# A change to a kernel

A Trainium2 kernel in raw Bass. Each change is traced through the code before it is run; then its result is given, and at the end why.

## The inputs

From the reference program:

~~~python
kernel_name = 'mk_seq_preln_d2_jaxref_r8_10a7f3'
~~~

The reference program's inputs, by name, type and shape:

~~~text
L0_attn_x: float32 [4, 512, 256]
L0_attn_Wq: float32 [256, 256]
L0_attn_Wk: float32 [256, 256]
L0_attn_Wv: float32 [256, 256]
L0_attn_Wo: float32 [256, 256]
L0_ffn_W_up: float32 [1024, 256]
L0_ffn_W_gate: float32 [1024, 256]
L0_ffn_W_down: float32 [256, 1024]
L1_attn_w_qkv: float32 [768, 256]
L1_attn_b_qkv: float32 [768]
L1_attn_w_out: float32 [256, 256]
L1_attn_b_out: float32 [256]
L1_ffn_gate_w: float32 [16, 256]
L1_ffn_gate_b: float32 [16]
L1_ffn_w1_shared: float32 [256, 176]
L1_ffn_w2_shared: float32 [176, 256]
L1_ffn_w3_shared: float32 [256, 176]
L1_ffn_w1_routed: float32 [16, 256, 176]
L1_ffn_w2_routed: float32 [16, 176, 256]
L1_ffn_w3_routed: float32 [16, 256, 176]
~~~

## The kernel

This version passes the check below. Parts that the changes do not touch are left out, as marked.

~~~python
# ... lines 1 to 4 stand in the diff
ACT = mybir.ActivationFunctionType
F32 = mybir.dt.float32
F32R = mybir.dt.float32r
BF16 = mybir.dt.bfloat16
X = mybir.AxisListType.X
P = 128
D = 256
KH = D // P
B, T = 4, 512
TJ = T // P
NTOK = B * T
# ... lines 16 to 21 left out
NE, EH = 16, 176
HID = NE * EH
TOP_K = 4
PAIR = 2 * P
NPAIRS = 1 + HID // PAIR
GROUP = 16
# ... lines 28 to 30 left out
LOGIT_PAD = 20
# ... lines 32 to 35 left out
V_BANK = 2
WO_BANK = (4, 5, 0, 1)
HALF = T // 2
ROUTER_PARTS = 7
ROUTER_PAIR = 1
LN0_AGGR = 3
LAG = 2
T_BANK, PO_BANK = 6, 7
LOGIT_BANK = PO_BANK
# ... lines 45 to 70 left out
UNITS = [x for x in ORDER if x[0] in ("score", "scoreT")]
TURNS = [x for x in ORDER if x[0].startswith("turn")]
TURN_READS = {"turn_k": 2, "turn_q": 1, "turn_shifted_q": 1, "turn_out": 1}
N_TURN_READS = sum(TURN_READS[k] for k, _, _ in TURNS)
# ... lines 75 to 84 stand in the diff
def unit_slot(unit):
    return UNITS.index(unit) % 3
def load_expert_step(sp, wstage, u, slot, w1, w3, w2, done):
# ... lines 88 to 95 stand in the diff
        def sem(name):
            return ctx.enter_context(nc.semaphore(name))
        ps = ctx.enter_context(nc.psum_tensor("ps", [P, 8, 512], F32))
        wq0 = sb("wq0", [P, 2, KH, 3 * D], F32R)
        wo0s = sb("wo0s", [P, 2, KH, D], F32R)
        wq1 = sb("wq1", [P, 2, KH, 3 * D], F32R)
        wo1s = sb("wo1s", [P, 2, KH, D], F32R)
        gws = sb("gws", [P, 2, KH, NE], F32R)
        tup = sb("tup", [P, KH, FF], F32R)
        tgate = sb("tgate", [P, KH, FF], F32R)
        tdown = sb("tdown", [P, FM, D], F32R)
# ... lines 107 to 111 left out
        tnhalf = sb("tnhalf", [P, 3])
        tsgd = sb("tsgd", [P, 1])
# ... lines 114 to 121 stand in the diff
        epsc = sb("epsc", [P, TJ])
        halfc = sb("halfc", [P, TJ])
        xin = sb("xin", [P, TJ, D])
        xres = sb("xres", [P, TJ, D])
        xn = sb("xn", [P, TJ, D])
        xt = sb("xt", [P, 2, KH, T], F32R)
        xt0 = sb("xt0", [P, 2, KH, T], F32R)
        vh = sb("vh", [P, TJ, NH, 32])
        ka = sb("ka", [P, 4, T], F32R)
        kb = sb("kb", [P, 4, T], F32R)
# ... lines 132 to 138 stand in the diff
        vareps = sb("vareps", [P, 2, TJ])
        rstd = sb("rstd", [P, 2, TJ])
        negm = sb("negm", [P, 2, TJ, 2])
        zinv = sb("zinv", [P, TJ, 4])
        nm1 = sb("nm1", [P, TJ])
# ... lines 144 to 160 stand in the diff
        ptr = big[:, 4096:8192].rearrange("p (l m t) -> p l m t", l=2, m=TJ)
        q1 = qv[:, 0:2 * T].rearrange("p (a t) -> p a t", a=2)
# ... lines 163 to 167 left out
        def by_tokens(bank):
            return ps[:, bank].rearrange("p (k t) -> p k t", k=KH)
# ... lines 170 to 172 left out
        split = sem("split")
# ... lines 174 to 191 left out
        xt_lo = sem("xt_lo")
# ... lines 193 to 236 left out
        out1_psum = sem("out1_psum")
        bias_added = sem("bias_added")
# ... lines 239 to 253 stand in the diff
        def staged(n):
            rows, cols = loads[n].shape
            c = rows // P
            return stage[:, n % 2, 0:c * cols].rearrange("p (c n) -> p c n", c=c)
# ... lines 258 to 260 left out
        def _(sp):
            def load_weights(n):
                sp.dma_start(staged(n), loads[n].rearrange("(c p) n -> p c n", p=P)).then_inc(
                    w_loaded[n % 2], 16)
            sp.dma_start(xin[:], x[0:T, :].rearrange("(j p) n -> p j n", p=P)).then_inc(x_loaded, 16)
            load_weights(0)
            load_weights(1)
            sp.dma_start(bqk[:], bqk1).then_inc(bias_loaded, 16)
            sp.dma_start(bv[:], bv1).then_inc(bias_loaded, 16)
            sp.dma_start(bo[:], bo1.to_broadcast([P, D])).then_inc(bias_loaded, 16)
            sp.dma_start(gb[:], gate_b.to_broadcast([P, NE])).then_inc(bias_loaded, 16)
            sp.wait_ge(qkv0_split, 2)
            load_weights(2)
            for n in range(3, len(loads)):
                sp.wait_ge(split_end, n - 2)
                load_weights(n)
            def batch(b, more):
                x3_rows = x3_d[bass.ts(b, T), :].rearrange("(j p) n -> p j n", p=P)
                if more:
                    x_rows = x[bass.ts(b + 1, T), :].rearrange("(j p) n -> p j n", p=P)
                    sp.wait_ge(x1_ready, b * TJ + TJ)
                    sp.dma_start(xin[:], x_rows).then_inc(x_loaded, 16)
                sp.wait_ge(x3_ready, b * TJ + TJ)
                sp.dma_start(x3_rows, xres[:]).then_inc(x3_stored, 16)
            with sp.Fori(0, B - 1) as b:
                batch(b, True)
# ... lines 287 to 294 stand in the diff
            def rstd_of(count, k):
                for g in range(2):
                    tiles = slice(2 * g, 2 * g + 2)
                    pool.wait_ge(aggr_done[k], TJ * count - 2 + 2 * g)
                    pool.tensor_tensor(vareps[:, k, tiles], mv[:, k, tiles, 1], epsc[:, tiles], ALU.add)\
# ... lines 300 to 303 left out
            pool.memset(ident[:], 0.0).then_inc(const_zero, 1)
# ... lines 305 to 310 left out
            for m in (ident, identb):
                pool.affine_select(out=m[:], in_=m[:], compare_op=ALU.not_equal, fill=1.0, base=0,
                                   pattern=[[-1, P]], channel_multiplier=1).then_inc(consts, 1)
            pool.affine_select(out=mask_q[:], in_=mask_q[:], compare_op=ALU.is_ge, fill=NEG, base=0,
                               pattern=[[-1, P]], channel_multiplier=1).then_inc(consts, 1)
            pool.affine_select(out=mask_k[:], in_=mask_k[:], compare_op=ALU.is_ge, fill=NEG, base=0,
                               pattern=[[1, P]], channel_multiplier=-1).then_inc(consts, 1)
# ... lines 318 to 358 left out
            def rest(b, more):
# ... lines 360 to 369 left out
                pool.tensor_tensor(xres[:], xres[:], bo[:].rearrange("p (a n) -> p a n", a=1).to_broadcast([P, TJ, D]),
                                   ALU.add).then_inc(bias_added, 1)
                if more:
                    pool.wait_ge(ctx_psum, b * 2 + 2)
                    pool.tensor_tensor(pfence[:], epsc[:, 0:1], epsc[:, 0:1], ALU.add)
# ... lines 375 to 377 left out
            prepare_weights()
            pool.wait_ge(bias_loaded, 64)
# ... lines 380 to 385 stand in the diff
                dve.bn_stats(stats[:, k, j], src[:, j]).then_inc(stats_done[k], 1)
            def aggregate(count, k, tiles):
                dve.wait_ge(stats_done[k], TJ * count - TJ + tiles[-1] + 1)
                dve.memset(fence[:], 0.0)
                for j in tiles:
                    dve.bn_aggr(mv[:, k, j], stats[:, k, j]).then_inc(aggr_done[k], 1)
            def normalised(count, k, src):
                for j in range(TJ):
                    if j % 2 == 0:
                        dve.wait_ge(rstd_done[k], 2 * count - 1 + j // 2)
                    dve.tensor_scalar(xn[:, j], src[:, j], mv[:, k, j, 0:1], rstd[:, k, j:j + 1],
                                      ALU.subtract, ALU.mult).then_inc(xn_ready[k], 1)
# ... lines 398 to 424 left out
            def attention(b, first):
                for event in ORDER:
# ... lines 427 to 434 left out
                    elif kind == "score":
# ... lines 436 to 438 left out
                        dve.tensor_reduce(negm[:, p % 2, u], ps[:, 2 * s:2 * s + 2, 0:P * (u + 1)], X, ALU.max,
                                          negate=True).then_inc(max_done, 1)
                        if u == TJ - 1:
# ... lines 442 to 445 left out
                            dve.tensor_tensor(qkt[:, :, 2 * p:2 * p + 2, AUX + 1], negm[:, p % 2],
                                              aux.bitcast(F32), ALU.subtract).then_inc(m_ready, 1)
                        if first and (p, u) in TERNARY_AT:
                            k = TERNARY_AT.index((p, u))
                            w = (tup, tgate, tdown)[k]
                            dve.wait_ge(below_done, k + 1)
                            dve.scalar_tensor_tensor(w[:, :, :].rearrange("p c n -> p (c n)"), stage[:, (UP + k) % 2],
# ... lines 453 to 459 stand in the diff
                        rows = ps[:, T_BANK].rearrange("p (j h c) -> p j h c", j=TJ, h=4)
                        dve.reciprocal(zinv[:], rows[:, :, :, HD]).then_inc(zinv_done, 1)
                        dve.wait_ge(zinv_done, b * 4 + g + 1)
                        dve.tensor_tensor(xn[:, :, 4 * HD * g:4 * HD * (g + 1)].rearrange("p j (h c) -> p j h c", h=4),
                                          rows[:, :, :, 0:HD],
                                          zinv[:].rearrange("p j (h a) -> p j h a", a=1).to_broadcast([P, TJ, 4, HD]),
                                          ALU.mult).then_inc(turn_read, 1)
# ... lines 467 to 471 left out
                for j in range(TJ):
                    dve.wait_ge(attn_psum, b * TJ + j + 1)
                    dve.tensor_tensor(xres[:, j], ps[:, WO_BANK[j], 0:D], xin[:, j], ALU.add).then_inc(x1_ready, 1)
                    if j:
                        tile_statistics(b, 1, j - 1, x1_ready)
            def feed_forward(b, more):
                for m in range(FM):
# ... lines 479 to 483 left out
                    dve.tensor_tensor(hid[:, r], ps[:, 2 * r + 1], gated[:, r], ALU.mult).then_inc(hid_done, 1)
# ... lines 485 to 502 left out
            def second_attention(b):
# ... lines 504 to 531 left out
                for g in range(2):
                    for c in range(2):
                        dve.wait_ge(pt1_hi, b * 4 + 2 * g + c + 1)
                        at = (slice(None), slice(2 * c, 2 * c + 2), slice(HALF * g, HALF * (g + 1)))
                        dve.tensor_tensor(ptr[:, 1][at], by_tokens(4 + 2 * g + c), ptr[:, 0][at].bitcast(F32),
                                          ALU.subtract).then_inc(pt1_lo, 1)
                for g in range(2):
                    dve.wait_ge(ctx_hi, b * 4 + 2 * g + 2)
                    for kh in range(KH):
                        dve.scalar_tensor_tensor(xt[:, 1, kh, HALF * g:HALF * (g + 1)], by_tokens(g)[:, kh],
                                                 bv[:, kh:kh + 1], xt[:, 0, kh, HALF * g:HALF * (g + 1)].bitcast(F32),
                                                 ALU.add, ALU.subtract).then_inc(ctx_lo, 1)
                for j in range(TJ):
# ... lines 545 to 547 left out
                    dve.tensor_tensor(xres[:, j], ps[:, 4 + j, 0:D], xres[:, j], ALU.add).then_inc(x3_ready, 1)
                    if j:
                        tile_statistics(b, 3, j - 1, x3_ready)
# ... lines 551 to 592 stand in the diff
                for g in range(2):
                    low_tokens(b, XT_LN1, g)
# ... lines 595 to 616 left out
            dve.tensor_tensor(wq0[:, 1], staged(0), wq0[:, 0].bitcast(F32), ALU.subtract).then_inc(qkv0_split, 1)
# ... lines 618 to 621 left out
            dve.wait_ge(bias_loaded, 64)
            with dve.Fori(0, B - 1) as b:
# ... lines 624 to 631 stand in the diff
                act.wait_ge(xt_psum, b * 2 * NXT + 2 * t + kh + 1)
                act.activation(xt[:, 0, kh], ps[:, XT_BANK[t] + kh], ACT.Copy).then_inc(xt_hi, 1)
            def high_tokens(b, t, g):
                at = slice(HALF * g, HALF * (g + 1))
                act.wait_ge(xt_psum, b * 2 * NXT + 2 * t + g + 1)
                act.activation(xt[:, 0, :, at], by_tokens(XT_BANK[t] + g), ACT.Copy).then_inc(xt_hi, 1)
            def high_halves0(b):
                for g in range(2):
                    at = slice(HALF * g, HALF * (g + 1))
                    act.wait_ge(xt0_psum, b * 2 + g + 1)
                    act.activation(xt0[:, 0, :, at], by_tokens(XT0_BANK + g), ACT.Copy).then_inc(xt0_hi, 1)
            def high_heads(b):
                for j in range(TJ):
                    act.wait_ge(qk_psum, b * TJ + j + 1)
                    bank = ps[:, j].rearrange("p (h a c) -> p h a c", h=2 * NH, a=1)
                    act.activation(qkt[:, j, 0:NH, 0:AUX].rearrange("p h (a c) -> p h a c", c=HD)[:, :, 0:3:2],
                                   bank[:, 0:NH].to_broadcast([P, NH, 2, HD]), ACT.Copy).then_inc(qk_hi, 1)
                    act.activation(qkt[:, j, NH:2 * NH, 0:AUX].rearrange("p h (a c) -> p h a c", c=HD)[:, :, 0:2],
                                   bank[:, NH:2 * NH].to_broadcast([P, NH, 2, HD]), ACT.Copy).then_inc(qk_hi, 1)
            def copy_values0(b):
                for g in range(2):
                    act.wait_ge(v_psum, b * 2 + g + 1)
                    act.activation(vh[:, 2 * g:2 * g + 2, :, 0:HD],
# ... lines 655 to 666 stand in the diff
                for event in ORDER:
                    kind, p, u = event
                    if kind in ("turn_k", "turn_q", "turn_shifted_q"):
                        if kind == "turn_k":
# ... lines 671 to 673 left out
                        elif kind == "turn_q":
# ... lines 675 to 682 left out
                        rows = P // 2 if kind == "turn_k" else P
                        act.activation(to, ps[0:rows, T_BANK], ACT.Copy).then_inc(turn_read, 1)
# ... lines 685 to 768 left out
            def keep_norm3(b):
                act.wait_ge(xt_lo, b * 2 * NXT + 2 * NXT)
                act.dma_start(xt4[:, bass.ts(b, 2 * KH)].bitcast(F32), xt[:].rearrange("p l k t -> p (l k) t").bitcast(F32))\
                    .then_inc(kept, 16)
                act.wait_ge(logits_psum, b + 1)
                act.activation(elog[0:NE], ps[0:NE, LOGIT_BANK], ACT.Exp, scale=-1.0).then_inc(elog_done, 1)
            loaded(act, 0)
            act.activation(wq0[:, 0], staged(0), ACT.Copy).then_inc(qkv0_split, 1)
# ... lines 777 to 780 left out
            act.wait_ge(bias_loaded, 64)
            with act.Fori(0, B - 1) as b:
# ... lines 783 to 790 stand in the diff
                for j in range(TJ):
                    mm = pe.transpose(ps[:, bank + kh, P * j:P * (j + 1)], src[:, j, P * kh:P * (kh + 1)], ident[:])
                mm.then_inc(xt_psum, 1)
            def turn_norm(bank, done, ready, count):
                for j in range(TJ):
                    pe.wait_ge(ready, count + j + 1)
                    for kh in range(KH):
                        mm = pe.transpose(by_tokens(bank + j // 2)[:, kh, P * (j % 2):P * (j % 2 + 1)],
                                          xn[:, j, P * kh:P * (kh + 1)], ident[:])
                    if j % 2:
                        mm.then_inc(done, 1)
            def halves_ready(b, t):
                for kh in range(KH):
                    pe.wait_ge(xt_lo, b * 2 * NXT + 2 * t + kh + 1)
            def product(out, left, right, start=True, stop=True):
                terms = [(l, r, kh) for kh in range(KH) for l, r in ((0, 0), (1, 0), (0, 1))]
                for n, (l, r, kh) in enumerate(terms):
                    mm = pe.matmul(out, left(l, kh), right(r, kh), start=start and n == 0,
# ... lines 809 to 826 left out
            def turn_probs(b):
                pe.wait_ge(probs_ready, b + 1)
                for j in range(TJ):
                    mm = pe.transpose(ps[0:NE, PO_BANK, P * j:P * (j + 1)], probs[:, j], ident[:])
                mm.then_inc(probt_psum, 1)
            def turn_norm3(b):
                turn_norm(XT_BANK[XT_LN3], xt_psum, xn_ready[1], b * 12 + 2 * TJ)
            def attention(b, first):
# ... lines 835 to 838 left out
                for event in ORDER:
# ... lines 840 to 856 left out
                    elif kind in ("score", "scoreT"):
# ... lines 858 to 867 left out
                        for h, keys in enumerate((ka, kb)):
                            if kind == "score":
# ... lines 870 to 872 left out
                                mm = pe.matmul(ps[:, 2 * s + h, d:d + P], identb[:], mask_q[:],
                                               start=False, stop=True)
                            else:
# ... lines 876 to 878 left out
                                mm = pe.matmul(ps[:, 2 * s + h, 0:P], identb[:], mask_k[:],
                                               start=False, stop=True)
                        mm.then_inc(scored if kind == "score" else scored_t, 1)
                    elif kind == "value":
# ... lines 883 to 885 left out
                        if n == 0 and not first:
                            pe.wait_ge(route, (b - 1) * N_ROUTE + 1)
                        if p % 2 == 0 and u == 0 and p:
                            pe.wait_ge(out_copied, b * 4 + p // 2)
                        for h in range(2):
                            at = 32 * (2 * (p % 2) + h)
                            mm = pe.matmul(ps[at:at + 32, PO_BANK, P * u:T], vh[:, u, 2 * p + h],
# ... lines 893 to 899 stand in the diff
                        pe.wait_ge(turn_read, b * N_TURN_READS + turn_reads(("turn_out", 1, 0)))
                        turn_half(XT_BANK[XT_Z], 0, xn)
                if not first:
                    turn_probs(b - 1)
# ... lines 904 to 906 left out
                for kh in range(KH):
                    pe.wait_ge(xt_lo, b * 2 * NXT + 2 * XT_Z + kh + 1)
                    for j in range(TJ):
                        for l, r in ((0, 0), (1, 0), (0, 1)):
                            mm = pe.matmul(ps[:, WO_BANK[j], 0:D], x_tile(j)(l, kh), wo0s[:, r, kh],
                                           start=kh == 0 and l == 0 and r == 0, stop=kh == 1 and r == 1)
                        if kh == 1:
                            mm.then_inc(attn_psum, 1)
                if not first:
                    pe.wait_ge(probt_ready, b)
# ... lines 917 to 943 left out
            def second_attention(b, more):
# ... lines 945 to 957 left out
                for j in range(TJ):
                    product(ps[:, j], lambda part, kh: qk1[:, part, kh, P * j:P * (j + 1)],
                            lambda part, kh: qk1[:, part, 2 + kh]).then_inc(s1_psum, 1)
                values(2)
                values(3)
                for j in range(TJ):
# ... lines 964 to 966 left out
                    for i in range(TJ):
                        mm = pe.transpose(by_tokens(4 + 2 * (j // 2) + i // 2)[:, i % 2, P * (j % 2):P * (j % 2 + 1)],
                                          p1[:, j, P * i:P * (i + 1)], ident[:])
                    mm.then_inc(pt1_psum, 1)
                for g in range(2):
                    pe.wait_ge(pt1_lo, b * TJ + 2 * g + 2)
                    for hh in range(KH):
                        at = slice(HALF * g, HALF * (g + 1))
                        for i in range(TJ):
                            for l, r in ((0, 0), (1, 0), (0, 1)):
                                mm = pe.matmul(by_tokens(g)[:, hh], v1[:, l, i, P * hh:P * (hh + 1)], ptr[:, r, i, at],
                                               start=i == 0 and l == 0 and r == 0, stop=i == TJ - 1 and r == 1)
                        if hh == KH - 1:
                            mm.then_inc(ctx_psum, 1)
                pe.wait_ge(split_end, 3)
                for j in range(TJ):
# ... lines 983 to 989 stand in the diff
                    .then_inc(logits_psum, 1)
            def turn_logits(b):
                pe.wait_ge(elog_done, b + 1)
                for j in range(TJ):
                    mm = pe.transpose(ps[:, LOGIT_BANK, P * j:P * (j + 1)], elog[:, P * j:P * (j + 1)], ident[:])
                mm.then_inc(logits_turned, 1)
            def rest(b, more):
# ... lines 997 to 1002 left out
                if more:
# ... lines 1004 to 1010 stand in the diff
            pe.wait_ge(qkv0_split, 2)
# ... lines 1012 to 1016 left out
            with pe.Fori(0, B - 1) as b:
# ... lines 1018 to 1044 stand in the diff
        w_hi = sem("e_w_hi")
        w_lo = sem("e_w_lo")
        up_psum = sem("e_up_psum")
        h1_copied = sem("h1_copied")
# ... lines 1049 to 1053 left out
        y_used = sem("y_used")
        half_psum = sem("half_psum")
        acc_zeroed = sem("acc_zeroed")
        acc_done = sem("acc_done")
# ... lines 1058 to 1061 left out
        SUM_BANKS = ((6, 7), (2, 5))
# ... lines 1063 to 1071 left out
        def _(sp):
            def load_routing(u, slot):
                for s in range(2):
                    at = (2 * u + s - 2) * (P // GROUP)
                    rows = routing_d[bass.ds(at, P // GROUP), :].rearrange("(g a) n -> g a n", a=1)
                    sp.dma_start(routing[:, slot, s], rows.to_broadcast([P // GROUP, GROUP, NTOK]))\
                        .then_inc(routing_loaded[slot], 16)
            def load(u, slot):
                sp.wait_ge(y_ready, NU * (u - 1))
                load_expert_step(sp, wstage, u, slot, w1, w3, w2, w_loaded[slot])
                load_routing(u, slot)
            sp.wait_ge(kept, 32 * B)
            load_routing(1, 1)
            sp.dma_start(x3[:], x3_d.rearrange("(j p) n -> p j n", p=P)).then_inc(x3_loaded, 16)
            with sp.Fori(1, LOOPS + 1) as k:
                load(2 * k, 0)
                load(2 * k + 1, 1)
            for c in range(B):
                sp.wait_ge(summed, c + 1)
                sp.dma_start(out[bass.ts(c, T), :].rearrange("(j p) n -> p j n", p=P),
                             x3[:, TJ * c:TJ * (c + 1)]).then_inc(stored, 16)
# ... lines 1093 to 1107 stand in the diff
                    pool.wait_ge(y_hi, NU * u + n + 1)
                    pool.tensor_tensor(ys[:, n % 4, 1], y[:, n % 2], ys[:, n % 4, 0].bitcast(F32), ALU.subtract)\
# ... lines 1110 to 1124 stand in the diff
                    act.wait_ge(up_psum, NU * u + n + 1)
                    if shared:
                        if n >= 2:
                            act.wait_ge(y_ready, n - 1)
                        act.activation(h1[:, r], ps[:, 3 * r], ACT.Silu).then_inc(h1_copied, 1)
                    else:
                        act.activation(h1[:, r], ps[:, 3 * r], ACT.Copy).then_inc(h1_copied, 1)
# ... lines 1132 to 1137 stand in the diff
                    if n == 3 and not last:
# ... lines 1139 to 1145 stand in the diff
                step(2 * k + 2, 0, k + 1)
            step(NPAIRS - 1, 1, None, last=True)
# ... lines 1148 to 1159 stand in the diff
                    r = n % 2
                    dve.wait_ge(h1_copied, NU * u + n + 1)
                    if shared:
# ... lines 1163 to 1168 stand in the diff
                            dve.wait_ge(routing_loaded[slot], 32 * routed_round)
                        dve.wait_ge(y_lo, NU * u + n - 1)
                        dve.wait_ge(silu_done, NU * (u - 1) + n + 1)
                        tokens = bass.ts(n // 2, T)
                        dve.tensor_tensor(y[:, r], routing[:, slot, n % 2, tokens], act_h[:, r], ALU.mult)\
                            .then_inc(y_ready, 1)
                    if n % 2 and not (shared and n == 1):
                        c = n // 2 - 1
                        if c < 0:
# ... lines 1178 to 1186 stand in the diff
            step(NPAIRS - 1, 1, LOOPS + 1)
            accumulate(B * NPAIRS - 1, B - 1)
            dve.wait_ge(x3_loaded, 16)
            for c in range(B):
                dve.wait_ge(acc_turned, c + 1)
                rows = x3[:, TJ * c:TJ * (c + 1)]
                at = 3 * (c % 2)
                dve.tensor_tensor(rows, ps[:, at:at + 2].rearrange("p a (j n) -> p (a j) n", j=2), rows, ALU.add)\
                    .then_inc(summed, 1)
        @block.tensor
        def _(pe):
            def up(u, slot, n):
                r, c, s = n % 2, n // 2, n % 2
# ... lines 1200 to 1212 stand in the diff
                c, s = n // 2, n % 2
                shared = isinstance(u, int) and u == 0
# ... lines 1215 to 1223 stand in the diff
                mm.then_inc(y_used, 1)
            def step(u, slot):
# ... lines 1226 to 1231 stand in the diff
                        down(u - 1, 1 - slot, NU - 2 + n)
# ... lines 1233 to 1239 stand in the diff
                    pe.wait_ge(y_ready, NU * NPAIRS)
                if c >= 2:
                    pe.wait_ge(summed, c - 1)
                for j in range(TJ):
                    for half in range(KH):
# ... lines 1245 to 1251 stand in the diff
    routing_d = nc.dram_tensor("routing_kept", [HID // GROUP, NTOK], F32).ap()
    with ExitStack() as ctx:
        with nc.sbuf_tensor("stage", [P, 2, 2048], F32) as stage, nc.sbuf_tensor("below", [P, 2, 2048], BF16) as below, \
                nc.sbuf_tensor("absout", [P, 2048], BF16) as absout:
            pass
        xt4 = ctx.enter_context(nc.sbuf_tensor("xt4", [P, B * 2 * KH, T], F32R))
# ... lines 1258 to 1268 stand in the diff
    from concourse.bass_utils import run_bass_kernel_spmd as run
    a = {k: np.asarray(v) for k, v in inputs.items()}
    def padded(shared, axis):
        fill = [(0, 0), (0, 0)]
        fill[axis] = (0, PAIR - EH)
        return np.pad(shared, fill)
    def by_input(routed):
        return routed.transpose(1, 0, 2).reshape(D, HID)
    wqkv1, bqkv1 = a["L1_attn_w_qkv"], a["L1_attn_b_qkv"]
    arrays = {
        "x": a["L0_attn_x"].reshape(NTOK, D),
# ... lines 1280 to 1302 left out
~~~

## The check

Each version is built for the chip and then run in the instruction-level simulator with its race detector on. The run must end, and the outputs must be finite and agree with the reference within bounds. A version can fail by a data race, a semaphore race, a deadlock, NaN or inf, wrong values, a read of memory that it has not written, or a refusal by the build. The simulator fills memory that was never written with NaN and refuses most reads of bytes that still belong to an earlier tile.

## Change 1, to the kernel above

~~~diff
--- before.py
+++ after.py
@@ -1,4 +1,5 @@
 from contextlib import ExitStack
+from types import SimpleNamespace
 import concourse.bass as bass
 from concourse import mybir
 ALU = mybir.AluOpType
@@ -75,10 +76,11 @@
 TERNARY_AT = ((4, 0), (5, 3), (7, 3))
 ABS_AT = (("scoreT", 0, 0), ("scoreT", 1, 0), ("scoreT", 3, 0))
 NORM3_AT = ORDER[0]
-LOGITS_AT = ("turn_k", 1, 0)
+LOGITS_AT = ("turn_q", 0, 0)
 TURN_LOGITS_AT = ("score", 0, 1)
 Z_AT = ("value", NP - 1, TJ - 2)
 assert NORM3_AT[0] == "turn_k"
+N_ROUTE = 8 + 2 * TJ
 def turn_reads(event):
     n = TURNS.index(event)
     return sum(TURN_READS[k] for k, _, _ in TURNS[: n + 1])
@@ -88,8 +90,48 @@
     ats = [w1[:, bass.ts(u, PAIR)], w3[:, bass.ts(u, PAIR)], w2[bass.ts(u, PAIR), :]]
     for k in range(3):
         sp.dma_start(wstage[:, slot, k], ats[k].rearrange("(c p) n -> p c n", p=P)).then_inc(done, 16)
+def router(dve, r, logits, b, part):
+    at = b * N_ROUTE
+    s = r.score[:, :, 0:NE]
+    if part == 0:
+        dve.wait_ge(r.logits_turned, b + 1)
+        dve.tensor_scalar(r.prob[:], logits,
+                          1.0, None, ALU.add).then_inc(r.route, 1)
+        dve.wait_ge(r.route, at + 1)
+        dve.reciprocal(r.sigmoid[:], r.prob[:]).then_inc(r.route, 1)
+    elif part == 1:
+        dve.wait_ge(r.route, at + 2)
+        dve.tensor_tensor(s, r.sigmoid[:], r.gb[:].rearrange("p (a e) -> p a e", a=1).to_broadcast(
+            [P, TJ, NE]), ALU.add).then_inc(r.route, 1)
+    elif part == 2:
+        dve.wait_ge(r.route, at + 3)
+        dve.memset(r.fence[:], 0.0)
+        for j in range(TJ):
+            dve.max(r.top8[:, j], r.score[:, j]).then_inc(r.route, 1)
+    elif part == 3:
+        dve.wait_ge(r.route, at + 3 + TJ)
+        dve.tensor_reduce(r.topsum[:], r.top8[:, :, 0:TOP_K], X, ALU.add).then_inc(r.route, 1)
+        dve.tensor_copy(r.top4[:, :, 0:TOP_K], r.top8[:, :, 0:TOP_K]).then_inc(r.route, 1)
+    elif part == 4:
+        dve.wait_ge(r.route, at + 5 + TJ)
+        dve.reciprocal(r.topinv[:], r.topsum[:]).then_inc(r.route, 1)
+        for j in range(TJ):
+            dve.match_replace(r.others[:, j], r.top4[:, j], r.score[:, j], -3.0e38).then_inc(r.route, 1)
+    elif part == 5:
+        dve.wait_ge(r.route, at + 6 + 2 * TJ)
+        dve.tensor_tensor(r.prob[:], r.others[:, :, 0:NE], s, ALU.not_equal).then_inc(r.route, 1)
+        dve.wait_ge(r.route, at + 7 + 2 * TJ)
+        dve.tensor_tensor(r.prob[:], r.prob[:], s, ALU.mult).then_inc(r.route, 1)
+    else:
+        dve.wait_ge(r.route, at + 8 + 2 * TJ)
+        dve.tensor_tensor(r.probs[:], r.prob[:], r.topinv[:].rearrange(
+            "p (j a) -> p j a", a=1).to_broadcast([P, TJ, NE]), ALU.mult).then_inc(r.probs_ready, 1)
+def routing_rows(routing_d, b):
+    return routing_d[:, bass.ts(b, T)].rearrange("(e g) n -> e g n", e=NE)
+def routing_copies(probt):
+    return probt[:].rearrange("e (g n) -> e g n", g=1).to_broadcast([NE, EH // GROUP, T])
 def layers(nc, x, wqkv0, wo0, w_up, w_gate, w_down, wqkv1, bqk1, bv1, wo1, bo1, gate_w, gate_b,
-           w1, w3, w2, x3_d, routing_d, stage, below, absout, xt4, big, wstage, kept):
+           w1, w3, w2, x3_d, routing_d, stage, below, absout, xt4, big, wstage, w_first, kept, r):
     with ExitStack() as ctx:
         def sb(name, shape, dt=F32):
             return ctx.enter_context(nc.sbuf_tensor(name, shape, dt))
@@ -114,8 +156,6 @@
         bqk = sb("bqk", [P, 4])
         bv = sb("bv", [P, 2])
         bo = sb("bo", [P, D])
-        gb = sb("gb", [P, NE])
-        ident = sb("ident", [P, P])
         identb = sb("identb", [P, P], BF16)
         mask_q = sb("mask_q", [P, P], BF16)
         mask_k = sb("mask_k", [P, P], BF16)
@@ -132,7 +172,6 @@
         qv = sb("qv", [P, 4 * T], F32R)
         pt = sb("pt", [P, 3, 2, T])
         ot = sb("ot", [P, 2, T])
-        fence = sb("fence", [P, 1])
         pfence = sb("pfence", [P, 1])
         stats = sb("stats", [P, 2, TJ, 6])
         mv = sb("mv", [P, 2, TJ, 2])
@@ -144,17 +183,11 @@
         nm1s = sb("nm1s", [P, TJ])
         rs1 = sb("rs1", [P, TJ])
         ri1 = sb("ri1", [P, TJ])
-        elog = sb("elog", [P, T])
-        sigmoid = sb("sigmoid", [P, TJ, NE])
-        score = sb("score", [P, TJ, LOGIT_PAD])
-        top8 = sb("top8", [P, TJ, 8])
-        top4 = sb("top4", [P, TJ, 8])
-        topsum = sb("topsum", [P, TJ])
-        topinv = sb("topinv", [P, TJ])
-        others = sb("others", [P, TJ, LOGIT_PAD])
-        prob = sb("prob", [P, TJ, NE])
-        probs = sb("probs", [P, TJ, NE])
-        probt = sb("probt", [NE, T])
+        elog, score, top4, probs, probt, gb, ident, fence = \
+            r.elog, r.score, r.top4, r.probs, r.probt, r.gb, r.ident, r.fence
+        route, probs_ready, logits_turned = r.route, r.probs_ready, r.logits_turned
+        probt_psum, probt_ready = r.probt_psum, r.probt_ready
+        logits = ps[:, LOGIT_BANK].rearrange("p (j e) -> p j e", j=TJ)[:, :, 0:NE]
         qkt = big[:, :].rearrange("p (j h c) -> p j h c", j=TJ, h=2 * NH)
         hs = big[:, :].rearrange("p (l m t) -> p l m t", l=2, m=FM)
         qk1 = big[:, 0:4096].rearrange("p (l m t) -> p l m t", l=2, m=4)
@@ -239,15 +272,12 @@
         x3_ready = sem("x3_ready")
         x3_stored = sem("x3_stored")
         first_loaded = sem("first_loaded")
+        second_loaded = sem("second_loaded")
+        first_hi = sem("first_hi")
+        first_lo = sem("first_lo")
         logits_psum = sem("logits_psum")
         elog_done = sem("elog_done")
-        logits_turned = sem("logits_turned")
-        route = sem("route")
-        probs_ready = sem("probs_ready")
-        probt_psum = sem("probt_psum")
-        probt_ready = sem("probt_ready")
         N_CONSTS = 13
-        N_ROUTE = 8 + 2 * TJ
         block = ctx.enter_context(nc.Block())
         loads = [wqkv0, wo0, wqkv1, wo1, gate_w, w_up, w_gate, w_down]
         UP, DOWN = 5, 7
@@ -287,8 +317,9 @@
             batch(B - 1, False)
             sp.wait_ge(ctx_psum, 2 * B)
             load_expert_step(sp, wstage, 0, 0, w1, w3, w2, first_loaded)
-            load_expert_step(sp, wstage, 1, 1, w1, w3, w2, first_loaded)
-            sp.wait_ge(first_loaded, 96)
+            load_expert_step(sp, wstage, 1, 1, w1, w3, w2, second_loaded)
+            sp.wait_ge(first_loaded, 48)
+            sp.wait_ge(second_loaded, 48)
             sp.wait_ge(x3_stored, 16 * B)
         @block.gpsimd
         def _(pool):
@@ -380,6 +411,12 @@
             with pool.Fori(0, B - 1) as b:
                 rest(b, True)
             rest(B - 1, False)
+            pool.wait_ge(first_hi, 1)
+            pool.tensor_tensor(w_first[0][:, 1], wstage[:, 0, 0:2], w_first[0][:, 0].bitcast(F32), ALU.subtract)\
+                .then_inc(first_lo, 1)
+            pool.wait_ge(first_hi, 2)
+            pool.tensor_tensor(w_first[1][:, 1], wstage[:, 0, 2], w_first[1][:, 0].bitcast(F32), ALU.subtract)\
+                .then_inc(first_lo, 1)
         @block.vector
         def _(dve):
             def statistics(k, j, src):
@@ -453,7 +490,7 @@
                                                      thalf[:, k:k + 1], below[:, k % 2], ALU.is_gt, ALU.subtract)\
                                 .then_inc(split_end, 1)
                         if not first and p >= ROUTER_PAIR and TJ * (p - ROUTER_PAIR) + u < ROUTER_PARTS:
-                            router(b - 1, TJ * (p - ROUTER_PAIR) + u)
+                            router(dve, r, logits, b - 1, TJ * (p - ROUTER_PAIR) + u)
                     elif kind == "turn_out":
                         g = p
                         dve.wait_ge(turned, b * len(TURNS) + TURNS.index(event) + 1)
@@ -551,42 +588,6 @@
             def low_norm3(b):
                 for g in range(2):
                     low_tokens(b, XT_LN3, g)
-            def router(b, part):
-                at = b * N_ROUTE
-                s = score[:, :, 0:NE]
-                if part == 0:
-                    dve.wait_ge(logits_turned, b + 1)
-                    dve.tensor_scalar(prob[:], ps[:, LOGIT_BANK].rearrange("p (j e) -> p j e", j=TJ)[:, :, 0:NE],
-                                      1.0, None, ALU.add).then_inc(route, 1)
-                    dve.wait_ge(route, at + 1)
-                    dve.reciprocal(sigmoid[:], prob[:]).then_inc(route, 1)
-                elif part == 1:
-                    dve.wait_ge(route, at + 2)
-                    dve.tensor_tensor(s, sigmoid[:], gb[:].rearrange("p (a e) -> p a e", a=1).to_broadcast(
-                        [P, TJ, NE]), ALU.add).then_inc(route, 1)
-                elif part == 2:
-                    dve.wait_ge(route, at + 3)
-                    dve.memset(fence[:], 0.0)
-                    for j in range(TJ):
-                        dve.max(top8[:, j], score[:, j]).then_inc(route, 1)
-                elif part == 3:
-                    dve.wait_ge(route, at + 3 + TJ)
-                    dve.tensor_reduce(topsum[:], top8[:, :, 0:TOP_K], X, ALU.add).then_inc(route, 1)
-                    dve.tensor_copy(top4[:, :, 0:TOP_K], top8[:, :, 0:TOP_K]).then_inc(route, 1)
-                elif part == 4:
-                    dve.wait_ge(route, at + 5 + TJ)
-                    dve.reciprocal(topinv[:], topsum[:]).then_inc(route, 1)
-                    for j in range(TJ):
-                        dve.match_replace(others[:, j], top4[:, j], score[:, j], -3.0e38).then_inc(route, 1)
-                elif part == 5:
-                    dve.wait_ge(route, at + 6 + 2 * TJ)
-                    dve.tensor_tensor(prob[:], others[:, :, 0:NE], s, ALU.not_equal).then_inc(route, 1)
-                    dve.wait_ge(route, at + 7 + 2 * TJ)
-                    dve.tensor_tensor(prob[:], prob[:], s, ALU.mult).then_inc(route, 1)
-                else:
-                    dve.wait_ge(route, at + 8 + 2 * TJ)
-                    dve.tensor_tensor(probs[:], prob[:], topinv[:].rearrange(
-                        "p (j a) -> p j a", a=1).to_broadcast([P, TJ, NE]), ALU.mult).then_inc(probs_ready, 1)
             def rest(b, more):
                 tile_statistics(b, 1, TJ - 1, x1_ready)
                 normalised(b * 3 + 1, 1, xres)
@@ -624,8 +625,6 @@
                 rest(b, True)
                 attention(b + 1, False)
             rest(B - 1, False)
-            for part in range(ROUTER_PARTS):
-                router(B - 1, part)
         @block.scalar
         def _(act):
             def high_half(b, t, kh):
@@ -655,12 +654,10 @@
                                    ps[:, V_BANK + g].rearrange("p (j h c) -> p j h c", j=2, h=NH),
                                    ACT.Copy).then_inc(v_ready, 1)
             def keep_routing(b):
-                rows = routing_d[:, bass.ts(b, T)].rearrange("(e g) n -> e g n", e=NE)
                 act.wait_ge(probt_psum, b + 1)
                 act.activation(probt[:], ps[0:NE, PO_BANK], ACT.Copy).then_inc(probt_ready, 1)
                 act.wait_ge(probt_ready, b + 1)
-                act.dma_start(rows, probt[:].rearrange("e (g n) -> e g n", g=1).to_broadcast([NE, EH // GROUP, T]))\
-                    .then_inc(kept, 16)
+                act.dma_start(routing_rows(routing_d, b), routing_copies(probt)).then_inc(kept, 16)
             def attention(b, first):
                 if not first:
                     high_norm3(b - 1)
@@ -783,8 +780,9 @@
                 rest(b, True)
                 attention(b + 1, False)
             rest(B - 1, False)
-            act.wait_ge(kept, 32 * B - 16)
-            keep_routing(B - 1)
+            act.wait_ge(first_loaded, 48)
+            act.activation(w_first[0][:, 0], wstage[:, 0, 0:2], ACT.Copy).then_inc(first_hi, 1)
+            act.activation(w_first[1][:, 0], wstage[:, 0, 2], ACT.Copy).then_inc(first_hi, 1)
         @block.tensor
         def _(pe):
             def turn_half(bank, kh, src):
@@ -893,7 +891,7 @@
                                            pt[:, n % 3, h, 0:w], start=u == 0, stop=u == TJ - 1)
                         mm.then_inc(pv_done, 1)
                     if not first and event == LOGITS_AT:
-                        logits(b - 1)
+                        make_logits(b - 1)
                     if not first and event == TURN_LOGITS_AT:
                         turn_logits(b - 1)
                     if event == Z_AT:
@@ -983,7 +981,7 @@
                     if j % 2 == 0:
                         pe.wait_ge(ctx_lo, b * 4 + j + 2)
                     product(ps[:, 4 + j, 0:D], x_tile(j), lambda part, kh: wo1s[:, part, kh]).then_inc(out1_psum, 1)
-            def logits(b):
+            def make_logits(b):
                 halves_ready(b, XT_LN3)
                 pe.wait_ge(split_end, 4)
                 product(ps[0:NE, LOGIT_BANK], lambda part, kh: gws[:, part, kh], lambda part, kh: xt[:, part, kh])\
@@ -1004,7 +1002,7 @@
                     project(b + 1)
                 else:
                     turn_norm3(b)
-                    logits(b)
+                    make_logits(b)
                     turn_logits(b)
             pe.wait_ge(consts, 4)
             turn_norm0(0)
@@ -1018,27 +1016,25 @@
                 rest(b, True)
                 attention(b + 1, False)
             rest(B - 1, False)
-            turn_probs(B - 1)
-def experts(nc, w1, w3, w2, x3_d, routing_d, xt4, wstage, kept, out):
+def experts(nc, w1, w3, w2, x3_d, routing_d, xt4, wstage, w_first, kept, rt, out):
     with ExitStack() as ctx:
         def sb(name, shape, dt=F32):
             return ctx.enter_context(nc.sbuf_tensor(name, shape, dt))
         def sem(name):
             return ctx.enter_context(nc.semaphore(name))
         ps = ctx.enter_context(nc.psum_tensor("eps", [P, 8, 512], F32))
+        last_logits = ps[:, LOGIT_BANK].rearrange("p (j e) -> p j e", j=TJ)[:, :, 0:NE]
+        turned_probs = ps[0:NE, 2]
         routing = sb("routing", [P, 2, 2, NTOK])
         x3 = sb("x3", [P, NTOK // P, D])
         acc = sb("acc", [P, KH, NTOK])
-        ident = sb("eident", [P, P])
-        w13s = sb("w13s", [P, 2, 2, 2, KH, PAIR], F32R)
-        w2s = sb("w2s", [P, 2, 2, 2, D], F32R)
+        w13s = (w_first[0], sb("w13_odd", [P, 2, 2, KH, PAIR], F32R)[:])
+        w2s = (w_first[1], sb("w2_odd", [P, 2, 2, D], F32R)[:])
         h1 = sb("h1", [P, 2, T])
         gate = sb("gate", [P, 2, T])
         act_h = sb("act_h", [P, 2, T])
         y = sb("y", [P, 2, T])
         ys = sb("ys", [P, 4, 2, T], F32R)
-        zeroed = sem("e_zeroed")
-        ident_ready = sem("e_ident_ready")
         routing_loaded = [sem("routing_loaded_even"), sem("routing_loaded_odd")]
         x3_loaded = sem("x3_loaded")
         w_loaded = [sem("e_w_loaded_even"), sem("e_w_loaded_odd")]
@@ -1093,15 +1089,11 @@
             sp.wait_ge(stored, 16 * B)
         @block.gpsimd
         def _(pool):
-            pool.memset(ident[:], 0.0).then_inc(zeroed, 1)
-            pool.wait_ge(zeroed, 1)
-            pool.affine_select(out=ident[:], in_=ident[:], compare_op=ALU.not_equal, fill=1.0, base=0,
-                               pattern=[[-1, P]], channel_multiplier=1).then_inc(ident_ready, 1)
             def split_low(u, slot):
-                pool.wait_ge(w_hi, 2 * u + 2)
-                pool.tensor_tensor(w13s[:, slot, 1], wstage[:, slot, 0:2], w13s[:, slot, 0].bitcast(F32),
+                pool.wait_ge(w_hi, 2 * u)
+                pool.tensor_tensor(w13s[slot][:, 1], wstage[:, slot, 0:2], w13s[slot][:, 0].bitcast(F32),
                                    ALU.subtract).then_inc(w_lo, 1)
-                pool.tensor_tensor(w2s[:, slot, 1], wstage[:, slot, 2], w2s[:, slot, 0].bitcast(F32), ALU.subtract)\
+                pool.tensor_tensor(w2s[slot][:, 1], wstage[:, slot, 2], w2s[slot][:, 0].bitcast(F32), ALU.subtract)\
                     .then_inc(w_lo, 1)
             def step(u, slot):
                 for n in range(NU):
@@ -1110,15 +1102,15 @@
                         .then_inc(y_lo, 1)
                     if n == 3 and not (isinstance(u, int) and u == NPAIRS - 1):
                         split_low(u + 1, 1 - slot)
-            split_low(0, 0)
+            pool.memset(acc[:, :, bass.ts(B - 1, T)], 0.0).then_inc(acc_zeroed, 1)
             steps(pool, step)
         @block.scalar
         def _(act):
             def split(slot, round_):
                 if round_ is not None:
                     act.wait_ge(w_loaded[slot], 48 * round_)
-                act.activation(w13s[:, slot, 0], wstage[:, slot, 0:2], ACT.Copy).then_inc(w_hi, 1)
-                act.activation(w2s[:, slot, 0], wstage[:, slot, 2], ACT.Copy).then_inc(w_hi, 1)
+                act.activation(w13s[slot][:, 0], wstage[:, slot, 0:2], ACT.Copy).then_inc(w_hi, 1)
+                act.activation(w2s[slot][:, 0], wstage[:, slot, 2], ACT.Copy).then_inc(w_hi, 1)
             def step(u, slot, next_round, shared=False, last=False):
                 for n in range(NU):
                     r = n % 2
@@ -1132,6 +1124,12 @@
                         act.wait_ge(gate_done, NU * (u - 1) + n + 1)
                         act.activation(act_h[:, r], gate[:, r], ACT.Silu).then_inc(silu_done, 1)
                     act.wait_ge(y_ready, NU * u + n + 1)
+                    if shared and n == 3:
+                        act.wait_ge(kept, 32 * B - 16)
+                        act.wait_ge(rt.probt_psum, B)
+                        act.activation(rt.probt[:], turned_probs, ACT.Copy).then_inc(rt.probt_ready, 1)
+                        act.wait_ge(rt.probt_ready, B)
+                        act.dma_start(routing_rows(routing_d, B - 1), routing_copies(rt.probt)).then_inc(kept, 16)
                     if not (shared and n < 4):
                         act.wait_ge(y_used, NU * u + n - 3)
                     act.activation(ys[:, n % 4, 0], y[:, r], ACT.Copy).then_inc(y_hi, 1)
@@ -1139,7 +1137,6 @@
                         if not shared:
                             act.wait_ge(y_used, NU * u)
                         split(1 - slot, next_round)
-            split(0, None)
             step(0, 0, None, shared=True)
             with act.Fori(0, LOOPS) as k:
                 step(2 * k + 1, 1, k + 1)
@@ -1148,12 +1145,14 @@
         @block.vector
         def _(dve):
             def accumulate(c, chunk):
-                dve.wait_ge(half_psum, c + 1)
-                dve.tensor_tensor(acc[:, 0, bass.ts(chunk, T)], ps[:, SUM_BANKS[chunk % 2][0]], acc[:, 0, bass.ts(chunk, T)], ALU.add)\
-                    .then_inc(acc_done, 1)
-                dve.wait_ge(y_used, 2 * c + 2)
-                dve.tensor_tensor(acc[:, 1, bass.ts(chunk, T)], ps[:, SUM_BANKS[chunk % 2][1]], acc[:, 1, bass.ts(chunk, T)], ALU.add)\
-                    .then_inc(acc_done, 1)
+                for half, full in enumerate(((half_psum, c + 1), (y_used, 2 * c + 2))):
+                    dve.wait_ge(*full)
+                    total = acc[:, half, bass.ts(chunk, T)]
+                    sums = ps[:, SUM_BANKS[chunk % 2][half]]
+                    if isinstance(c, int) and c < B - 1:
+                        dve.tensor_copy(total, sums).then_inc(acc_done, 1)
+                    else:
+                        dve.tensor_tensor(total, sums, total, ALU.add).then_inc(acc_done, 1)
             def step(u, slot, routed_round):
                 shared = isinstance(u, int) and u == 0
                 for n in range(NU):
@@ -1163,6 +1162,9 @@
                         if n >= 2:
                             dve.wait_ge(y_lo, n - 1)
                         dve.tensor_tensor(y[:, r], ps[:, 3 * r + 1], h1[:, r], ALU.mult).then_inc(y_ready, 1)
+                        if n < 2:
+                            for part in range((0, 4)[n], (4, ROUTER_PARTS)[n]):
+                                router(dve, rt, last_logits, B - 1, part)
                     else:
                         dve.tensor_tensor(gate[:, r], ps[:, 3 * r + 1], h1[:, r], ALU.mult).then_inc(gate_done, 1)
                         if n == 0:
@@ -1178,9 +1180,8 @@
                             accumulate(B * u - 1, B - 1)
                         else:
                             accumulate(B * u + c, c)
-            dve.memset(acc[:], 0.0).then_inc(acc_zeroed, 1)
+            step(0, 0, None)
             dve.wait_ge(acc_zeroed, 1)
-            step(0, 0, None)
             with dve.Fori(0, LOOPS) as k:
                 step(2 * k + 1, 1, k + 1)
                 step(2 * k + 2, 0, k + 1)
@@ -1200,13 +1201,13 @@
                 shared = isinstance(u, int) and u == 0
                 if not (shared and n < 2):
                     pe.wait_ge(y_ready, NU * u + n - 1)
-                if n == 0:
-                    pe.wait_ge(w_hi, 2 * u + 2)
-                    pe.wait_ge(w_lo, 2 * u + 2)
+                if n == 0 and not shared:
+                    pe.wait_ge(w_hi, 2 * u)
+                    pe.wait_ge(w_lo, 2 * u)
                 for k in range(2):
                     terms = [(l, q, kh) for kh in range(KH) for l, q in ((0, 0), (1, 0), (0, 1))]
                     for i, (l, q, kh) in enumerate(terms):
-                        mm = pe.matmul(ps[:, 3 * r + k], w13s[:, slot, l, k, kh, P * s:P * (s + 1)],
+                        mm = pe.matmul(ps[:, 3 * r + k], w13s[slot][:, l, k, kh, P * s:P * (s + 1)],
                                        xt4[:, 2 * KH * c + KH * q + kh], start=i == 0, stop=i == len(terms) - 1)
                 mm.then_inc(up_psum, 1)
             def down(u, slot, n):
@@ -1215,9 +1216,13 @@
                 if s == 0 and not (shared and c < 2):
                     pe.wait_ge(acc_done, 2 * (B * u + c - 1))
                 pe.wait_ge(y_lo, NU * u + n + 1)
+                if shared and n == 0:
+                    pe.wait_ge(rt.route, (B - 1) * N_ROUTE + 1)
+                if shared and n == 2:
+                    pe.wait_ge(rt.probt_ready, B)
                 for half in range(KH):
                     for l, q in ((0, 0), (1, 0), (0, 1)):
-                        mm = pe.matmul(ps[:, SUM_BANKS[c % 2][half]], w2s[:, slot, l, s, P * half:P * (half + 1)], ys[:, n % 4, q],
+                        mm = pe.matmul(ps[:, SUM_BANKS[c % 2][half]], w2s[slot][:, l, s, P * half:P * (half + 1)], ys[:, n % 4, q],
                                        start=s == 0 and l == 0 and q == 0, stop=s == 1 and q == 1)
                     if s == 1 and half == 0:
                         mm.then_inc(half_psum, 1)
@@ -1226,6 +1231,11 @@
                 shared = isinstance(u, int) and u == 0
                 for n in range(NU):
                     up(u, slot, n)
+                    if shared and n == 3:
+                        pe.wait_ge(rt.probs_ready, B)
+                        for j in range(TJ):
+                            mm = pe.transpose(turned_probs[:, P * j:P * (j + 1)], rt.probs[:, j], rt.ident[:])
+                        mm.then_inc(rt.probt_psum, 1)
                     if n >= 2:
                         down(u, slot, n - 2)
                     elif not shared:
@@ -1233,7 +1243,6 @@
             steps(pe, step)
             down(NPAIRS - 1, 1, NU - 2)
             down(NPAIRS - 1, 1, NU - 1)
-            pe.wait_ge(ident_ready, 1)
             for c in range(B):
                 pe.wait_ge(acc_done, 2 * (B * (NPAIRS - 1) + c + 1))
                 if c == 0:
@@ -1245,7 +1254,7 @@
                         at = D * (j % 2) + P * half
                         first = T * c + P * j
                         mm = pe.transpose(ps[:, 3 * (c % 2) + j // 2, at:at + P], acc[:, half, first:first + P],
-                                          ident[:])
+                                          rt.ident[:])
                 mm.then_inc(acc_turned, 1)
 def program(nc, t, out):
     x3_d = nc.dram_tensor("x3_kept", [NTOK, D], F32).ap()
@@ -1258,11 +1267,36 @@
         with nc.sbuf_tensor("wstage", [P, 2, 3, 2, PAIR], F32) as wstage:
             pass
         big = ctx.enter_context(nc.sbuf_tensor("big", [P, 8192], F32R))
+        at = 2 * 3 * 2 * PAIR
+        w_first = (big[:, at:at + 4 * 2 * PAIR].rearrange("p (l k c n) -> p l k c n", l=2, k=2, c=2),
+                   big[:, at + 4 * 2 * PAIR:at + 6 * 2 * PAIR].rearrange("p (l c n) -> p l c n", l=2, c=2))
+        r = SimpleNamespace()
+        def sb(name, shape):
+            return ctx.enter_context(nc.sbuf_tensor(name, shape, F32))
+        r.elog = sb("elog", [P, T])
+        r.sigmoid = sb("sigmoid", [P, TJ, NE])
+        r.score = sb("score", [P, TJ, LOGIT_PAD])
+        r.top8 = sb("top8", [P, TJ, 8])
+        r.top4 = sb("top4", [P, TJ, 8])
+        r.topsum = sb("topsum", [P, TJ])
+        r.topinv = sb("topinv", [P, TJ])
+        r.others = sb("others", [P, TJ, LOGIT_PAD])
+        r.prob = sb("prob", [P, TJ, NE])
+        r.probs = sb("probs", [P, TJ, NE])
+        r.probt = sb("probt", [NE, T])
+        r.gb = sb("gb", [P, NE])
+        r.ident = sb("ident", [P, P])
+        r.fence = sb("fence", [P, 1])
+        r.route = ctx.enter_context(nc.semaphore("route"))
+        r.probs_ready = ctx.enter_context(nc.semaphore("probs_ready"))
+        r.logits_turned = ctx.enter_context(nc.semaphore("logits_turned"))
+        r.probt_psum = ctx.enter_context(nc.semaphore("probt_psum"))
+        r.probt_ready = ctx.enter_context(nc.semaphore("probt_ready"))
         kept = ctx.enter_context(nc.semaphore("kept"))
         layers(nc, t["x"], t["wqkv0"], t["wo0"], t["w_up"], t["w_gate"], t["w_down"], t["wqkv1"], t["bqk1"], t["bv1"],
                t["wo1"], t["bo1"], t["gate_w"], t["gate_b"], t["w1"], t["w3"], t["w2"], x3_d, routing_d,
-               stage, below, absout, xt4, big, wstage, kept)
-        experts(nc, t["w1"], t["w3"], t["w2"], x3_d, routing_d, xt4, wstage, kept, out)
+               stage, below, absout, xt4, big, wstage, w_first, kept, r)
+        experts(nc, t["w1"], t["w3"], t["w2"], x3_d, routing_d, xt4, wstage, w_first, kept, r, out)
 def kernel(**inputs):
     import numpy as np
     import concourse.bacc as bacc
~~~

### Trace

1. The diff, in order.
- `LOGITS_AT` moves to `("turn_q", 0, 0)`; `N_ROUTE` becomes global with the same value, 16.
- `router` becomes a shared function over `r`, plus `routing_rows` and `routing_copies`.
- `gb`, `ident`, `fence`, the router buffers and five semaphores move to `program`.
- Layers semaphores: `second_loaded`, `first_hi`, `first_lo` are new.
- Tail of layers: act copies high halves into `w_first`, pool the low halves. The last router, `turn_probs(B - 1)`, act's `wait_ge(kept, 32 * B - 16)` and `keep_routing(B - 1)` leave.
- Experts: slot 0 weights become views of `big`, slot 1 `w13_odd` and `w2_odd`. `w_hi`/`w_lo` targets fall by 2. The last router runs in step 0 with PSUM banks 7 and 2. `acc` is zeroed by pool for chunk 3 only; chunks 0 to 2 are first copied.

2. Do the `w_first` views fit? `at = 2*3*2*256 = 3072`. View 0 has 2*2*2*256 = 2048 elements, 3072 to 5120. View 1 has 1024, 5120 to 6144. `big` has 8192. `wstage` has 3072 elements and starts where `big` starts, so it ends exactly at `at`. No overlap.

3. Is `big` free when act writes `w_first`? `ptr` is `big[:, 4096:8192]`, read by the context matmuls. sp has `sp.wait_ge(ctx_psum, 2 * B)` = 8 before the loads, and act waits `first_loaded >= 48`, the full count of three DMAs. The chain runs matmul, sp, DMA, act, and pool follows through `first_hi` 1 and 2. Closed. `first_lo` has no wait; pool's last write reaches PE only across the end of the layers block. The passing kernel began experts with `dve.memset(acc[:])` over released layers bytes, so that point joins the engines. Whether it drains pool's last instruction is not printed.

4. Weight counts. Step 0 at n = 3 runs `split(1, None)`, `w_hi` = 2. Pool `split_low(1, 1)` waits 2*1 = 2. PE `up(1)` waits 2 and 2. At u = 2 the values are 4 and 4, and at the last, u = NPAIRS - 1 = 11, they are 22. Closed.

5. Router in step 0, with B = 4. dve n = 0 waits `logits_turned >= 4`, given by PE's layers tail `turn_logits(b)`, then reads bank 7, the same physical bank under `eps`. `up` writes banks 0, 1, 3, 4 only. `down` n = 0 writes banks 6 and 7 after `route >= 3*16+1 = 49`, the increment of the bank-7 read. Previous rounds end at 48: 2, 1, 4, 2, 5, 2 sum to 16. The order is closed.

6. Is there a cycle around bank 2? PE n = 3 waits `probs_ready >= 4`, made by dve at n = 1, which needs only `h1_copied >= 2`. Act n = 3 waits `y_ready >= 4`; dve n = 3 needs `h1_copied` 4 and `y_lo` 2, and pool gives the latter from act's n = 0, 1. PE transposes after `up(3)`. Act copies and gives `probt_ready` 4; PE `down(2)` at n = 4 waits for that before it writes banks 2 and 5. dve's first accumulation waits `y_used >= 2`, from `down(1)`, which follows the transposes. No cycle.

7. `acc`. Step 0 accumulates at n = 3, 5, 7 for c = 0, 1, 2, all plain ints below 3, so copies. Chunk 3 is first summed at u = 1 after `dve.wait_ge(acc_zeroed, 1)`. `acc_done` still rises 2 per call. Closed.

8. `xt4` chunk 3 is written by the DMA in `keep_norm3(B - 1)`, which increments `kept`. Who orders PE's `up(6)` after it? Act at n = 3 waits `kept >= 112`, all DMAs but the last routing one, then gives `probt_ready`; PE waits that in `down(2)` at n = 4, before `up(6)`. The destination is ordered. `probt` reuse is covered by the same wait.

9. The source of that DMA is `xt[:]`, a layers buffer. Formerly act waited `kept >= 32 * B - 16` inside layers, so `xt` had been read before its bytes were released. That wait is now after `act.wait_ge(y_ready, NU * u + n + 1)` with n = 3. What do experts write earlier? Offsets in bytes from the common base, after `big` and the `r` tensors:
- Layers: `wq0` to 12288, `wo0s` 16384, `wq1` 28672, `wo1s` 32768, `gws` 33024. `hs` splits 8192 as 2 * FM * 512, so FM = 8 and FF is taken as 1024; `tup` ends 41216, `tgate` 49408, `tdown` 57600.
- `tnhalf` and `tsgd` 16; `bqk`, `bv`, `bo` 1048; `identb` and masks 768; `epsc`, `halfc` 32; `xin`, `xres`, `xn` 12288. `xt` spans about 71752 + U to 79944 + U, where U is the size of the five left-out lines.
- Experts: `routing` to 32768, `x3` 49152, `acc` 65536, `w13_odd` 73728, `w2_odd` 77824, `h1` to 81920.
With U anywhere from 0 to about 10 KB, `h1` overlaps `xt`. With small U, `h1[:, 0]` at 77824 to 79872 lies in it.

10. Is the first write of `h1` ordered after the DMA read? `act.activation(h1[:, r], ps[:, 3 * r], ACT.Silu)` at n = 0 waits only `up_psum >= 1`. `up(0)` waits nothing. Act issued the DMA, but issue is not completion: the Trainium skill's DMA page says that the ordering an author has is the completion semaphore. Between issue and write act waits `logits_psum`, `first_loaded` and `up_psum`; none follows `kept`. sp's tail waits `first_loaded`, `second_loaded` and `x3_stored`, not `kept`. Those explicit tail waits on DMAs suggest that the end of a block does not wait for them. Act's lines 685 to 768 are left out and could hold another `kept` wait, though a wait for the very last norm copy was exactly the removed line.

11. Do other early writes hit `xt`? Pool's memset of `acc` chunk 3 covers 55296 to 57344 and 63488 to 65536, below `xt`; the `xres` store is waited by `x3_stored`. `w13_odd` and `w2_odd` are written after the n = 3 wait. sp's `routing` and `x3` loads follow `kept >= 128`. So `h1` is the exposed one.

12. `LOGITS_AT`: PE now writes bank 7 at an earlier event. `ORDER` and act's placement of `keep_norm3` are left out, so this is undecided.

13. Space: experts lose 12 KiB of weights plus 512 B of identity and gain about 6.3 KiB of router buffers; layers keep the same total. Fine.

14. Weighing: counts, banks and cycles close. The removed `kept` wait leaves a DMA read of `xt` unordered against act's first `h1` write over the same bytes. The forecast is a data race; the doubt is in the left-out lines and in what the block end waits for.

Verdict before the run: it fails with a data race (chance of passing: 42 in 100).

### Result

The version failed with a data race.

~~~text
RaceCondition: Single-core race (core 0)
WRITE(h1) without proper synchronization with prior op READ(xt) that updates kept to 112, but this WRITE only waited on kept >= 80. The prior op is SDMA packets on HWDGE queue of Activation (qActDynamicHW) engines 0,1,2,3,4,5,6,7,8,9,10,11,12,13,14,15 (#6 on engine 0).
Prior Instruction I-2239 : ACT DMACopy wait:S[xt_lo]>=32 out=[dt.float32@xt4_set+6144:[[8192, 128], [1, 2048]]] in=[dt.float32@xt_set:[[2048, 128], [1, 2048]]] queue=qActDynamicHW mode=Copy oob_is_err=True cce_op=AluOpType.bypass single_packet=False ant_dge_precooked=False  update:S[kept]+=16
Current Instruction I-4870 : ACT Activation wait:S[e_up_psum]>=1 out=[dt.float32@h1_set:[[1024, 128], [1, 512]]] in=[dt.float32@eps_set:[[4096, 128], [1, 512]], 0, 1, 0] func=ActivationFunctionType.Silu  update:S[h1_copied]++1
~~~

## Why change 1 failed

Another version passed the same check. Against the failing version (the hunks that bear on the fault; 4 others are left out):

~~~diff
--- before.py
+++ after.py
@@ -320,6 +319,7 @@
             load_expert_step(sp, wstage, 1, 1, w1, w3, w2, second_loaded)
             sp.wait_ge(first_loaded, 48)
             sp.wait_ge(second_loaded, 48)
+            sp.wait_ge(kept, 32 * B - 16)
             sp.wait_ge(x3_stored, 16 * B)
         @block.gpsimd
         def _(pool):
@@ -1125,7 +1124,6 @@
                         act.activation(act_h[:, r], gate[:, r], ACT.Silu).then_inc(silu_done, 1)
                     act.wait_ge(y_ready, NU * u + n + 1)
                     if shared and n == 3:
-                        act.wait_ge(kept, 32 * B - 16)
                         act.wait_ge(rt.probt_psum, B)
                         act.activation(rt.probt[:], turned_probs, ACT.Copy).then_inc(rt.probt_ready, 1)
                         act.wait_ge(rt.probt_ready, B)
~~~

In the layers block, `keep_norm3(B - 1)` issues a DMA that reads `xt` and raises `kept` to 32*4-16 = 112. The kernel before the change held `act.wait_ge(kept, 32 * B - 16)` on act's queue before the block ended, so the read was complete before the bytes of `xt` were released. Change 1 moved that wait into `step` of experts, at `shared and n == 3`, behind act's first write of `h1`. Those bytes overlap `xt` (message). I-4870 waits only for `e_up_psum` 1, and `up(0)` waits for nothing. The last `kept` value act had waited for is 80 (message); the line that waits for it is not printed. So I-2239 may still be reading while I-4870 writes.

The repair's `sp.wait_ge(kept, 32 * B - 16)` at the end of sp's layers stream puts the completion before the block's end, and the wait in experts becomes superfluous. This is a cure, not a silenced check. The deciding rule is in the skill's DMA page and the message: only the full semaphore count shows that a DMA is done; issuing it from the same engine does not. A chip has the same unordered overwrite, and corrupted `xt4` chunk 3 is possible there; how likely the timing makes it is not run.

The trace in hindsight. Steps 9 and 10 decided it: the offsets put `h1` over `xt`, and no printed wait on `kept` stands before the first `Silu`. The message settles the doubts about left-out lines: they hold the overlap, and act's last wait before I-4870 is for 80, not 112.

Step 13 is false in "gain about 6.3 KiB of router buffers": the sum is 6372 B, about 6.2 KiB. Step 9 used inferred FF = 1024 and an unknown U. Step 3's "so that point joins the engines" was a guess; no printed hunk of the repair adds a wait on `first_lo`. Step 12 rested on left-out lines, and no printed hunk of the repair touches `LOGITS_AT`. Step 5 closed only the order of the read of bank 7 through `eps`; the failing run stopped at another fault and four hunks of the passing version are not printed, so nothing shown here proves that read as it stood.

To carry over. When a wait on a DMA's completion moves out of a scope whose SBUF tensors are then released, lay the next scope's tensors over the DMA's source and check that the first write to those bytes still follows the full count.
